# A change to a kernel

A Trainium2 kernel in Tile for eight cores. Each change is traced through the code before it is run; then its result is given, and at the end why.

## The inputs

From the reference program:

~~~python
kernel_name = 'mk_adaln_d1_jaxref_r8_7c14a1'
~~~

The reference program's inputs, by name, type and shape, before any split over the cores:

~~~text
L0_attn_x: bfloat16 [8, 512, 128]
L0_attn_A: bfloat16 [64, 64]
L0_attn_Bw: bfloat16 [64, 128]
L0_attn_Bb: bfloat16 [64]
L0_attn_Cw: bfloat16 [128, 64]
L0_attn_Cb: bfloat16 [128]
L0_attn_Dw: bfloat16 [128, 128]
L0_attn_Db: bfloat16 [128]
L0_attn_W_ih: bfloat16 [384, 128]
L0_attn_b_ih: bfloat16 [384]
L0_attn_W_hh: bfloat16 [384, 128]
L0_attn_b_hh: bfloat16 [384]
L0_attn_proj_w: bfloat16 [128, 128]
L0_attn_proj_b: bfloat16 [128]
L0_attn_gate_w: bfloat16 [2, 128]
L0_attn_gate_b: bfloat16 [2]
L0_ffn_gate_w: bfloat16 [8, 128]
L0_ffn_w1: bfloat16 [8, 128, 512]
L0_ffn_b1: bfloat16 [8, 512]
L0_ffn_w2: bfloat16 [8, 512, 128]
L0_ffn_b2: bfloat16 [8, 128]
L0_c: bfloat16 [8, 128]
L0_wmod: bfloat16 [128, 768]
~~~

## The kernel

This version passes the check below.

~~~python
from contextlib import ExitStack
from concourse import mybir
import concourse.bass as bass
from concourse.masks import make_identity
F32 = mybir.dt.float32
BF = mybir.dt.bfloat16
F16 = mybir.dt.float16
I32 = mybir.dt.int32
AF = mybir.ActivationFunctionType
ALU = mybir.AluOpType
AX = mybir.AxisListType
ET = mybir.EngineType
CORES = ("core_a", "core_b", "hbm")
T = 512
D = 128
NG = 12
WU = 48
C = 8
NJ = 32
TOL_G = 2.0 ** -3.5
TOL_S = 2.0 ** -3
def input_shard_spec():
    return {"L0_attn_x": (CORES, None, None), "L0_c": (CORES, None)}
def kernel(tc, ins, outs):
    nc = tc.nc
    out = outs[0]
    g = lambda n: ins["L0_attn_" + n]
    te, ve, se, gp, sy = nc.tensor, nc.vector, nc.scalar, nc.gpsimd, nc.sync
    with ExitStack() as ctx:
        cp = ctx.enter_context(tc.tile_pool(name="const", bufs=1))
        wk = ctx.enter_context(tc.tile_pool(name="work", bufs=2))
        pp = ctx.enter_context(tc.tile_pool(name="psum", bufs=1, space=bass.MemoryType.PSUM))
        def bank(tag, shape, dt=F32):
            return pp.tile(shape, dt, name=tag, tag=tag)
        def toks(i, off=0):
            lo = off + 256 * (i // 2) + i % 2
            return slice(lo, lo + 255, 2)
        def load(eng, name, shape, src):
            t = cp.tile(shape, BF, name=name)
            dst = t[:].rearrange("p (a b) d -> p a (b d)", b=2) if name == "x" else t[:]
            eng.dma_start(out=dst, in_=src)
            return t
        order = tc.manual_schedule(engines={ET.PE, ET.Activation, ET.DVE, ET.Pool})
        order.__enter__()
        zer = cp.tile([128, 4, 128], F16, name="zer")
        ve.memset(zer[:], 0.0)
        eps = cp.tile([128, 1], F32, name="eps")
        ve.memset(eps[:], 1e-5)
        x = load(sy, "x", [128, 4, D], ins["L0_attn_x"][0].rearrange("(a p b) d -> p a b d", p=128, b=2).rearrange("p a b d -> p a (b d)"))
        wmod = load(gp, "wmod", [128, 768], ins["L0_wmod"][:, :])
        wih = load(se, "wih", [128, 3, D], g("W_ih")[:, :].rearrange("(c p) d -> p c d", p=128))
        ccol = load(sy, "ccol", [128, 1], ins["L0_c"][0].unsqueeze(1))
        se.preload_act_table_set("natural_log_exp_and_others")
        whh = load(se, "whh", [128, 3, D], g("W_hh")[:, :].rearrange("(c p) d -> p c d", p=128))
        bih = load(sy, "bih", [1, 384], g("b_ih")[:].unsqueeze(0))
        bhh = load(sy, "bhh", [1, 384], g("b_hh")[:].unsqueeze(0))
        sBw = load(sy, "sBw", [64, D], g("Bw")[:, :])
        sA = load(sy, "sA", [64, 2, 64], g("A")[:, :].unsqueeze(1).to_broadcast([64, 2, 64]))
        bbr = load(sy, "bbr", [1, 2, 64], g("Bb")[:].unsqueeze(0).unsqueeze(0).to_broadcast([1, 2, 64]))
        idb = cp.tile([128, 128], BF, name="idb")
        make_identity(nc, idb[:])
        sDw = load(sy, "sDw", [128, D], g("Dw")[:, :])
        sPw = load(sy, "sPw", [128, D], g("proj_w")[:, :])
        sCw = load(sy, "sCw", [128, 2, 64], g("Cw")[:, :].unsqueeze(1).to_broadcast([128, 2, 64]))
        sgw = load(sy, "sgw", [2, D], g("gate_w")[:, :])
        cbr = load(sy, "cbr", [128, 1], g("Cb")[:].unsqueeze(1))
        dbr = load(sy, "dbr", [128, 1], g("Db")[:].unsqueeze(1))
        pbr = load(sy, "pbr", [128, 1], g("proj_b")[:].unsqueeze(1))
        gbr = load(sy, "gbr", [1, 2], g("gate_b")[:].unsqueeze(0))
        fgw = load(sy, "fgw", [8, D], ins["L0_ffn_gate_w"][:, :])
        b1r = load(sy, "b1r", [32, D], ins["L0_ffn_b1"][:, :].rearrange("e (c p) -> (e c) p", p=128))
        b2r = load(sy, "b2r", [8, D], ins["L0_ffn_b2"][:, :])
        w2 = load(sy, "w2", [128, 32, D], ins["L0_ffn_w2"][:, :, :].rearrange("e (c p) h -> p (e c) h", p=128))
        w1 = load(sy, "w1", [128, 8, 512], ins["L0_ffn_w1"][:, :, :].rearrange("e h f -> h e f"))
        ones = cp.tile([1, D], BF, name="ones")
        gp.memset(ones[:], 1.0)
        half = cp.tile([1, 1], BF, name="half")
        gp.memset(half[:], 0.5)
        idh = cp.tile([128, 128], F16, name="idh")
        gp.tensor_copy(idh[:], idb[:])
        atb = cp.tile([128, 128], BF, name="atb")
        gp.memset(atb[:], 0.0)
        bxp = cp.tile([128, WU + 256], F16, name="bxp")
        G = [cp.tile([128, T + 2], F16, name=f"G{i}") for i in range(2)]
        for t_ in G:
            gp.memset(t_[:, 0:2], 0.0)
        GL = G[(NG - 1) % 2]
        INJ = cp.tile([128, 4, 4, 128], F16, name="INJ")
        nw = cp.tile([128, 192], F16, name="nw")
        idf = cp.tile([128, 128], F32, name="idf")
        w8 = cp.tile([128, 8], F32, name="w8")
        oneb = cp.tile([128, 1], BF, name="oneb")
        nid = nw[:, 64:192]
        gp.memset(nw[:], 0.0)
        gp.tensor_scalar(nid, idh[:], -1.0, None, ALU.mult)
        gp.tensor_copy(idf[:], idb[:])
        gp.memset(oneb[:], 1.0)
        zt = [[cp.tile([128, 130], F16, name=f"z{j}_{q}") for q in range(2)] for j in range(4)]
        hT = cp.tile([128, T], F16, name="hT")
        wihT = cp.tile([128, 3, D], BF, name="wihT")
        whhT = cp.tile([128, 3, D], BF, name="whhT")
        bwT = cp.tile([128, 64], BF, name="bwT")
        oW = cp.tile([128, 3, D], F16, name="oW")
        cwT, dwT, pwT = oW[:, 0, :], oW[:, 1, :], oW[:, 2, :]
        gwT = cp.tile([128, 2], BF, name="gwT")
        fb_ = cp.tile([128, 40], F32, name="fb_")
        fgT, b1T = fb_[:, 0:8], fb_[:, 8:40]
        modc = cp.tile([128, 6], F32, name="modc")
        bcol = cp.tile([128, 7], F32, name="bcol")
        gcol = cp.tile([128, 2], F32, name="gcol")
        sgn = cp.tile([128, 2], F32, name="sgn")
        dg = cp.tile([128, 2, D], F16, name="dg")
        gbB = cp.tile([128, D], F32, name="gbB")
        on = cp.tile([128, 128], F16, name="on")
        gp.memset(on[:], 1.0)
        gx = cp.tile([128, 4, 2], F32, name="gx")
        ybr = cp.tile([1, 2, D], F16, name="ybr")
        w2g = cp.tile([128, 32, D], BF, name="w2g")
        b2g = cp.tile([8, D], F16, name="b2g")
        S = cp.tile([128, 256], F16, name="S")
        Sw = cp.tile([128, NJ], F16, name="Sw")
        Shi = cp.tile([128, 256], BF, name="Shi")
        Slo = cp.tile([128, 256], BF, name="Slo")
        st = cp.tile([128, 4, 6], F32, name="st")
        mv = cp.tile([128, 4, 2], F32, name="mv")
        sd = cp.tile([128, 4], F32, name="sd")
        rs = cp.tile([128, 4], F32, name="rs")
        xn = cp.tile([128, 4, D], F16, name="xn")
        csb = cp.tile([128, 1], F16, name="csb")
        cc_ = cp.tile([128, 3], F32, name="cc_")
        def keep_clock(n, tag="X3"):
            warm = bank(tag, [128, 512])
            for _ in range(n):
                te.matmul(warm[:], zer[:, 0, :], zer[:].rearrange("p a b -> p (a b)"), start=True, stop=True)
        keep_clock(6)
        wtp = bank("ZA", [128, 3, D], BF)
        for k in range(3):
            te.transpose(wtp[:, k, :], wih[:, k, :], idb[:])
        keep_clock(1)
        wtq = bank("s0", [128, 3, D], BF)
        for k in range(3):
            te.transpose(wtq[:, k, :], whh[:, k, :], idb[:])
        keep_clock(1)
        for i in range(4):
            ve.bn_stats(st[:, i, :], x[:, i, :])
        ve.tensor_scalar(cc_[:, 0:1], ccol[:], -80.0, None, ALU.max)
        for i in range(4):
            ve.bn_aggr(mv[:, i, :], st[:, i, :])
        se.activation(cc_[:, 1:2], cc_[:, 0:1], AF.Exp, scale=-1.0)
        se.activation(sd[:], mv[:, :, 1], AF.Ln, bias=eps[:])
        ve.tensor_copy(wihT[:, 0:2, :], wtp[:, 0:2, :])
        ve.tensor_scalar(cc_[:, 1:2], cc_[:, 1:2], 1.0, None, ALU.add)
        ve.tensor_copy(wihT[:, 2, :], wtp[:, 2, :])
        ve.reciprocal(cc_[:, 2:3], cc_[:, 1:2])
        ve.tensor_scalar(csb[:], ccol[:], cc_[:, 2:3], None, ALU.mult)
        se.activation(rs[:], sd[:], AF.Exp, scale=-0.5)
        se.preload_act_table_set("silu_and_others")
        mcp = bank("X0", [128, 16])
        for k, j in enumerate((1, 4, 0, 3, 2, 5)):
            te.matmul(mcp[:, k:k + 1], wmod[:, j * D:(j + 1) * D], csb[:, 0:1], start=True, stop=True)
        xtp = [bank(z_, [128, 256], F16) for z_ in ("ZB", "ZA")]
        for i in (3, 0, 1, 2):
            (gp if i == 3 else ve).tensor_scalar(xn[:, i, :], x[:, i, :], mv[:, i, 0:1], rs[:, i:i + 1], ALU.subtract, ALU.mult)
        for i in (0, 1, 2, 3):
            te.transpose(xtp[i // 2][:, i % 2 * D:(i % 2 + 1) * D], xn[:, i, :], idh[:])
        ve.tensor_scalar(modc[:, 0:2], mcp[:, 0:2], 1.0, None, ALU.add)
        ve.tensor_copy(modc[:, 2:6], mcp[:, 2:6])
        for j in range(4):
            for q in range(2):
                gp.memset(zt[j][q][:, 0:2], 0.0)
        for e in range(8):
            gp.memset(w8[:, e:e + 1], float(8 - e))
        mcq = bank("X1", [128, 16])
        one_, hf_ = ones[:, 0:1], half[:, 0:1]
        col = lambda row, q: row[:, q * D:(q + 1) * D]
        for k, (rows, wt) in enumerate((
                ((col(bih, 0), col(bhh, 0)), one_), ((col(bih, 1), col(bhh, 1)), one_), ((col(bih, 2),), one_),
                ((col(bhh, 2),), hf_), ((bbr[:].rearrange("o a b -> o (a b)"),), one_),
                ((col(bih, 0), col(bhh, 0)), hf_), ((col(bih, 1), col(bhh, 1)), hf_))):
            for m, row in enumerate(rows):
                te.matmul(mcq[:, k:k + 1], row, wt, start=m == 0, stop=m == len(rows) - 1)
        stp = bank("s1", [128, 128], BF)
        te.transpose(stp[:, 64:128], sBw[:], idb[0:64, 0:64])
        te.transpose(stp[:, 0:64], sA[:].rearrange("m a k -> m (a k)"), idb[0:64, 0:64])
        keep_clock(1)
        ile = lambda ap: ap.rearrange("d (q p) -> d p q", q=2)
        two = lambda ap: ap.rearrange("d (p q) -> d p q", q=2)
        ve.tensor_scalar(two(hT[:, 0:256]), ile(xtp[0][:]), modc[:, 0:1], modc[:, 2:3], ALU.mult, ALU.add)
        se.activation(two(hT[:, 256:512]), ile(xtp[1][:]), AF.Identity, bias=modc[:, 2:3], scale=modc[:, 0:1])
        se.copy(whhT[:, 0:2, :], wtq[:, 0:2, :])
        se.copy(bcol[:], mcq[:, 0:7])
        ve.tensor_copy(bwT[:], stp[:, 64:128])
        ve.tensor_copy(atb[0:64, 0:64], stp[0:64, 0:64])
        ve.tensor_copy(atb[64:128, 64:128], stp[64:128, 0:64])
        ve.tensor_scalar(whhT[:, 2, :], wtq[:, 2, :], 0.5, None, ALU.mult)
        for j in range(3):
            gp.tensor_copy(INJ[:, j, 0, :], bcol[:, 3:4].to_broadcast([128, 128]))
        state = [None]
        step_no = [-WU]
        live = {}
        last = []
        def ssm_pe():
            s = step_no[0]
            if s >= C:
                return
            if "ssm" not in live:
                live["ssm"] = bank("s1", [128, 2, NJ])
            p = live["ssm"][:, s % 2, :]
            i0 = WU + s
            te.matmul(p, idh[:], bxp[:, i0:i0 + 8 * (NJ - 1) + 1:8], start=True, stop=state[0] is None)
            if state[0] is not None:
                te.matmul(p, atb[:], state[0], start=False, stop=True)
            live["p"] = p
        def ssm_act():
            s = step_no[0]
            if s >= C:
                return
            step_no[0] += 1
            if s >= 0:
                o = S[:, s:s + 8 * (NJ - 1) + 1:8]
            elif s == -1:
                o = Sw[:]
            else:
                o = wk.tile([128, NJ], F16, name="ss")[:]
            last.append(se.activation(o, live["p"], AF.Silu))
            state[0] = o
        first = cp.tile([128, 2, 4, 128], F16, name="first")
        X = {}
        Z = [bank(z_, [128, 4, 128]) for z_ in ("ZA", "ZB")]
        U = {}
        NU = 4 * NG
        def unit(u):
            if u not in U:
                j = u % 4
                U[u] = {q: wk.tile([128, 128], F16, name=f"{q}{j}")[:] for q in ("tr", "tz", "zc", "pm", "nn")}
                U[u]["z"] = zt[j][(u // 4) % 2]
                if u < 4:
                    U[u]["tr"], U[u]["tz"] = first[:, 0, u, :], first[:, 1, u, :]
            return U[u]
        def zr(u, q):
            return Z[(u + 1 + q) % 2][:, 2 * ((u % 4) // 2) + q, :]
        def pe_inj(u):
            if 4 <= u < NU:
                if u % 4 not in X:
                    X[u % 4] = bank(f"X{u % 4}", [128, 2, 128])
                te.matmul(X[u % 4][:], idh[:], INJ[:, u % 4, 0:2, :], start=True, stop=False, skip_group_check=True)
        def keep_warm(u, n):
            for _ in range(n):
                te.matmul(X[u % 4][:], zer[:, 0, :], zer[:, 0:2, :], start=False, stop=False, skip_group_check=True)
        def pe_w(u):
            if 4 <= u < NU:
                k, j = u // 4, u % 4
                hp = G[(k - 1) % 2][:, 128 * j + 1:128 * j + 129]
                te.matmul(X[j][:, 1, :], whhT[:, 0, :], hp, start=False, stop=False, skip_group_check=True)
                te.matmul(X[j][:, 0, :], whhT[:, 2, :], hp, start=False, stop=True, skip_group_check=True)
        def pe_wz(u):
            if 4 <= u < NU:
                k, j = u // 4, u % 4
                hp = G[(k - 1) % 2][:, 128 * j + 1:128 * j + 129]
                te.matmul(zr(u, 0), idh[:], INJ[:, j, 2, :], start=True, stop=False, skip_group_check=True)
                te.matmul(zr(u, 0), whhT[:, 1, :], hp, start=False, stop=True, skip_group_check=True)
        def act_r(u):
            if 4 <= u < NU:
                j, t_ = u % 4, unit(u)
                se.activation(t_["tr"], X[j][:, 1, :], AF.Tanh, scale=0.5)
        def act_z(u):
            if 4 <= u < NU:
                j, t_ = u % 4, unit(u)
                se.activation(t_["tz"], zr(u, 0), AF.Tanh, scale=0.5)
        def pool_zc(u):
            if 0 <= u < NU:
                gp.tensor_scalar(unit(u)["zc"], unit(u)["tz"], -0.5, 0.5, ALU.mult, ALU.add)
        def pool_zz(u):
            if 0 <= u < NU:
                gp.tensor_scalar(unit(u)["z"][:, 2:130], unit(u)["tz"], 0.5, 0.5, ALU.mult, ALU.add)
        def dve_pm(u):
            if 4 <= u < NU:
                j, t_ = u % 4, unit(u)
                ve.scalar_tensor_tensor(t_["pm"], t_["tr"], 1.0, X[j][:, 0, :], ALU.add, ALU.mult)
            elif u < 4:
                ve.tensor_scalar(unit(u)["pm"], unit(u)["tr"], 1.0, bcol[:, 3:4], ALU.add, ALU.mult)
        def pe_injn(u):
            if 0 <= u < NU:
                te.matmul(zr(u, 1), idh[:], INJ[:, u % 4, 3, :], start=True, stop=False, skip_group_check=True)
        def pe_pm(u):
            if 0 <= u < NU:
                te.matmul(zr(u, 1), idh[:], unit(u)["pm"], start=False, stop=True, skip_group_check=True)
        def act_n(u):
            if 0 <= u < NU:
                last.append(se.activation(unit(u)["nn"], zr(u, 1), AF.Tanh))
        def dve_b(u):
            if 0 <= u:
                t_, lo = unit(u), 128 * (u % 4)
                ve.tensor_tensor(G[(u // 4) % 2][:, lo + 2:lo + 130], t_["zc"], t_["nn"], ALU.mult)
        def dve_scan(u):
            if 0 <= u:
                g_ = G[(u // 4) % 2][:, 128 * (u % 4) + 1:128 * (u % 4) + 130]
                ve.tensor_tensor_scan(g_, unit(u)["z"][:, 1:130], g_, 0.0, ALU.mult, ALU.add)
        flag = cp.tile([1, 1], I32, name="flag")
        def okays():
            gp.tensor_scalar(okb[:], okt[:], 1.0, None, ALU.is_le)
        def decide():
            tot = live["row"] = bank("X1", [128, 2 * D])
            for q in range(3):
                live["tot"] = te.matmul(tot[0:1, 0:1], okb[:, q:q + 1], oneb[:], start=q == 0, stop=q == 2)
            last.append(se.copy(flag[:], tot[0:1, 0:1]))
        def gate_row():
            tot = live["row"]
            te.matmul(tot[:, D:], on[:], dg[:, 1, :], start=True, stop=True)
            se.copy(gbB[:], tot[:, D:])
        extra = {}
        def later(n, f):
            extra.setdefault(n, []).append(f)
        gt = cp.tile([128, 4, 2], F32, name="gt")
        def prep(n):
            if n == 5:
                ve.tensor_scalar(dg[:, 0, :], idh[:], gcol[:, 0:1], None, ALU.mult)
            elif n == 6:
                ve.tensor_scalar(dg[:, 1, :], idh[:], gcol[:, 1:2], None, ALU.mult)
            elif n in (8, 10, 12):
                q = (n - 8) // 2
                if q == 0:
                    live["tw"] = bank("s0", [128, 512])
                w = (sCw[:].rearrange("f a s -> f (a s)"), sDw[:], sPw[:])[q]
                te.matmul(live["tw"][:, q * D:(q + 1) * D], w, dg[:, 0, :], start=True, stop=True)
            elif n == 14:
                tw = live["tw"]
                te.matmul(tw[:, 384:386], sgw[:], idb[0:2, 0:2], start=True, stop=True)
                te.matmul(tw[:, 386:394], fgw[:], idb[0:8, 0:8], start=True, stop=True)
                te.matmul(tw[:, 394:426], b1r[:], idb[0:32, 0:32], start=True, stop=True)
            elif n == 15:
                ve.tensor_copy(gwT[:], live["tw"][:, 384:386])
            elif n in (16, 17, 18):
                q = n - 16
                se.copy(oW[:, q, :], live["tw"][:, q * D:(q + 1) * D])
            elif n == 19:
                ve.tensor_copy(fb_[:], live["tw"][:, 386:426])
            elif n == 21:
                p = live["gp"] = bank("s0", [128, 512])
                gl = p[:, 0:8].rearrange("p (i k) -> p i k", i=4)
                te.matmul(gl, ones[:], gbr[:].unsqueeze(1).to_broadcast([1, 4, 2]), start=True, stop=False, skip_group_check=True)
                for i in range(4):
                    te.matmul(gl[:, i, :], hT[:, toks(i)], gwT[:], start=False, stop=True, skip_group_check=True)
            elif n == 22:
                p = live["gp"]
                te.matmul(p[0:1, 128:256], cbr[:], dg[:, 0, :], start=True, stop=False, skip_group_check=True)
                te.matmul(p[0:1, 128:256], dbr[:], dg[:, 0, :], start=False, stop=True, skip_group_check=True)
                te.matmul(p[0:1, 256:384], pbr[:], dg[:, 0, :], start=True, stop=True, skip_group_check=True)
            elif n == 24:
                se.activation(gt[:], live["gp"][:, 0:8].rearrange("p (i k) -> p i k", i=4), AF.Tanh, scale=0.5)
            elif n == 25:
                ve.tensor_scalar(gx[:], gt[:], 0.5, 0.5, ALU.mult, ALU.add)
                se.copy(ybr[:], live["gp"][0:1, 128:384].rearrange("p (a d) -> p a d", a=2))
            elif 29 <= n < 34:
                y0_part(n - 29)
        def after(later_, earlier):
            for e_ in earlier:
                tc.add_manual_dep(later_.ins, e_.ins.name, mybir.DependencyInfo(
                    mybir.DependencyClass.NoSync, mybir.DependencyReason.DATA), reason="table order")
        okt = cp.tile([128, 3], F32, name="okt")
        okb = cp.tile([128, 3], BF, name="okb")
        junk = cp.tile([128, 256], F16, name="junk")
        def seams():
            dsp = bank("s1", [128, NJ])
            te.matmul(dsp[:], idh[:], Sw[:], start=True, stop=False, skip_group_check=True)
            te.matmul(dsp[:, 1:NJ], nid, S[:, 7:8 * (NJ - 1):8], start=False, stop=False, skip_group_check=True)
            te.matmul(dsp[:, 0:1], nw[:, 0:128], S[:, 255:256], start=False, stop=True, skip_group_check=True)
            se.activation(junk[:, 0:NJ], dsp[:], AF.Square, scale=1.0 / TOL_S, accum_out=okt[:, 2:3])
        def change(h):
            a_, b_ = G[(NG - 2) % 2], G[(NG - 1) % 2]
            p = live.setdefault("chg", None) or bank("X0", [128, T])
            live["chg"] = p
            sl = slice(2 + 256 * h, 258 + 256 * h)
            te.matmul(p[:, 256 * h:256 * h + 256], idh[:], a_[:, sl], start=True, stop=False, skip_group_check=True)
            te.matmul(p[:, 256 * h:256 * h + 256], nid, b_[:, sl], start=False, stop=True, skip_group_check=True)
        def measure(h):
            se.activation(junk[:], live["chg"][:, 256 * h:256 * h + 256], AF.Square, scale=1.0 / TOL_G, accum_out=okt[:, h:h + 1])
        x1 = cp.tile([128, 4, D], F32, name="x1")
        t1s = cp.tile([128, 4, D], F32, name="t1s")
        def y0_part(k):
            if k == 0:
                live["y"] = bank("s0", [128, 4, D])
                te.matmul(live["y"][:], ones[:], ybr[:, 0:1, :].to_broadcast([1, 4, D]), start=True, stop=False, skip_group_check=True)
            else:
                te.matmul(live["y"][:, k - 1, :], hT[:, toks(k - 1)], dwT, start=False, stop=False, skip_group_check=True)
        def y1_half(hf, parts):
            rows = slice(64 * hf, 64 * hf + 64)
            for q in range(2):
                for p_ in parts:
                    te.matmul(live["y"][:, 2 * hf + q, :], p_[rows, q:256:2], oW[rows, 0, :], start=False, stop=p_ is parts[-1], skip_group_check=True)
        def y1_scale(i):
            ys = wk.tile([128, D], F32, name="ys")
            se.mul(ys[:], live["y"][:, i, :], gx[:, i, 0:1])
            live["t1s"] = gp.tensor_tensor(t1s[:, i, :], ys[:], x[:, i, :], ALU.add)
        def idle(n):
            if "idle" not in live:
                live["idle"] = bank("X2", [128, T])
            for _ in range(n):
                te.matmul(live["idle"][:], zer[:, 0, :], zer[:].rearrange("p a b -> p (a b)"), start=True, stop=True)
        def y2_bias():
            y2 = bank("s1", [128, 4, D])
            b = te.matmul(y2[:], ones[:], ybr[:, 1:2, :].to_broadcast([1, 4, D]), start=True, stop=False, skip_group_check=True)
            return y2
        def sp():
            if "sp" not in live and step_no[0] < C:
                live["sp"] = True
                ssm_pe()
        def sa():
            if live.pop("sp", None):
                ssm_act()
        gin = {k: bank(b_, [128, 2, 256]) for k, b_ in enumerate(("X2", "X3", "X0"))}
        def gate_in(k, h):
            te.matmul(gin[k][:, h, :], wihT[:, k, :], hT[:, 256 * h:256 * h + 256], start=True, stop=True)
        def first_gate(q, h):
            se.activation(first[:, q, 2 * h:2 * h + 2, :], gin[q][:, h, :].rearrange("p (s t) -> p s t", s=2),
                          AF.Tanh, scale=0.5, bias=bcol[:, 5 + q:6 + q])
        def inj_n(h):
            ve.tensor_scalar(INJ[:, 2 * h:2 * h + 2, 3, :], gin[2][:, h, :].rearrange("p (s t) -> p s t", s=2),
                             bcol[:, 2:3], None, ALU.add)
        def inj_rz(q, h):
            se.activation(INJ[:, 2 * h:2 * h + 2, 1 + q, :], gin[q][:, h, :].rearrange("p (s t) -> p s t", s=2),
                          AF.Identity, bias=bcol[:, q:q + 1])
        bp = bank("s0", [128, WU + 256])
        gate_in(0, 0)
        gate_in(2, 0)
        gate_in(1, 0)
        first_gate(0, 0)
        inj_n(0)
        first_gate(1, 0)
        keep_clock(1, "s1")
        gate_in(0, 1)
        gate_in(2, 1)
        pe_injn(0)
        pe_injn(1)
        dve_pm(0)
        dve_pm(1)
        pe_pm(0)
        pe_pm(1)
        gate_in(1, 1)
        ve.tensor_scalar(unit(0)["zc"], unit(0)["tz"], -0.5, 0.5, ALU.mult, ALU.add)
        inj_n(1)
        pool_zz(0)
        pool_zc(1)
        pool_zz(1)
        mg = modc[:, 4:6]
        gp.tensor_scalar(sgn[:], mg, 0.0, 2.0, ALU.is_ge, ALU.mult)
        gp.tensor_scalar(sgn[:], sgn[:], -1.0, None, ALU.add)
        gp.tensor_tensor(gcol[:], mg, sgn[:], ALU.mult)
        gp.tensor_scalar(gcol[:], gcol[:], 0.25, None, ALU.max)
        gp.tensor_tensor(gcol[:], gcol[:], sgn[:], ALU.mult)
        gp.tensor_copy(INJ[:, 3, 0, :], bcol[:, 3:4].to_broadcast([128, 128]))
        te.matmul(bp[:], bbr[:].rearrange("o a b -> o (a b)"), one_.to_broadcast([1, WU + 256]), start=True, stop=False, skip_group_check=True)
        te.matmul(bp[0:64, WU:], bwT[:], hT[:, 0:256], start=False, stop=True, skip_group_check=True)
        te.matmul(bp[64:128, :], bwT[:], hT[:, 256 - WU:512], start=False, stop=True, skip_group_check=True)
        te.matmul(bp[0:64, 0:WU], zer[:, 0, 0:64], zer[:, 0, 0:WU], start=True, stop=True, skip_group_check=True)
        keep_clock(1, "s1")
        first_gate(0, 1)
        act_n(0)
        act_n(1)
        first_gate(1, 1)
        inj_rz(0, 0)
        slot = [(act_r, 3), (pe_wz, 3), (pe_injn, 2), (dve_b, 0), (dve_pm, 2), (pool_zz, 2), (pe_pm, 2), (pe_inj, 4),
                (dve_scan, 0), (pool_zc, 2), (act_z, 3), (act_n, 2), (pe_w, 4)]
        steps_at = {0: [sp], 4: [sa], 10: [sp], 14: [sa], 21: [sp], 25: [sa], 31: [sp], 35: [sa]}
        for n in range(NU):
            if n < 4:
                two_ = n % 3 == 2
                if two_:
                    sp()
                    sa()
                if n != 1:
                    act_r(n + 3)
                    pe_wz(n + 3)
                if n > 1:
                    pe_injn(n + 2)
                if not two_ and n > 1:
                    sp()
                dve_b(n)
                if n <= 1:
                    pe_injn(n + 2)
                if n == 2:
                    dve_scan(n)
                dve_pm(n + 2)
                if not two_:
                    sa()
                pe_pm(n + 2)
                if n == 1:
                    act_r(4)
                    act_n(3)
                    se.copy(bxp[:], bp[:])
                    pe_wz(4)
                if n >= 2:
                    pe_inj(n + 4)
                prep(n)
                if n != 2:
                    dve_scan(n)
                pool_zc(n + 2)
                act_z(n + 3)
                pool_zz(n + 2)
                if two_:
                    sp()
                    sa()
                if n != 1:
                    act_n(n + 2)
                if n == 0:
                    inj_rz(1, 0)
                if n == 1:
                    inj_rz(0, 1)
                if n == 2:
                    inj_rz(1, 1)
                if n < 2:
                    pe_inj(n + 4)
                if 0 < n < 4:
                    keep_warm(n + 4, 1)
                pe_w(n + 4)
            else:
                for q, (f, ahead) in enumerate(slot + [(None, 0)]):
                    for h in steps_at.get(n % 3 * (len(slot) + 1) + q, ()):
                        h()
                    if f:
                        f(n + ahead)
                    if f is pe_inj:
                        prep(n)
            if n == NU - 7:
                change(0)
            if step_no[0] == C and "sp" not in live:
                step_no[0] += 1
                seams()
            if n == NU - 5:
                change(1)
                measure(0)
            if n == NU - 4:
                y1_half(0, [S])
                measure(1)
                y1_scale(0)
            if n == NU - 3:
                okays()
                y1_scale(1)
                decide()
                y1_half(1, [S])
                y1_scale(2)
                y1_scale(3)
                y2 = y2_bias()
                gate_row()
                idle(1)
        assert step_no[0] > C
        order.__exit__(None, None, None)
        xn2 = cp.tile([128, 4, D], F32, name="xn2")
        h2f = cp.tile([128, T], F32, name="h2f")
        h2b = cp.tile([128, T], BF, name="h2b")
        selw = cp.tile([128, 4, 8], F32, name="selw")
        sel16 = cp.tile([128, 4, 8], F16, name="sel16")
        acc = cp.tile([128, 4, D], F32, name="acc")
        mine = cp.tile([128, 4, D], BF, name="mine")
        every = [cp.tile([128, 8, 256], BF, name=f"every{q}") for q in range(2)]
        s2 = cp.tile([128, 4, 6], F32, name="s2")
        m2 = cp.tile([128, 4, 2], F32, name="m2")
        d2 = cp.tile([128, 4], F32, name="d2")
        r2 = cp.tile([128, 4], F32, name="r2")
        rot = [0]
        def ubank(shape, dt=F32):
            rot[0] += 1
            return bank(("X0", "X1", "X2", "s0", "s1", "X3")[rot[0] % 6], shape, dt)
        def fuse():
            mark = se.copy(junk[0:1, 0:1], GL[0:1, T + 1:T + 2])
            table = se.preload_act_table_set("natural_log_exp_and_others")
            after(table, [mark])
            for i in range(4):
                te.matmul(y2[:, i, :], GL[:, toks(i, 2)], pwT, start=False, stop=True, skip_group_check=True)
            warm = bank("X3", [128, T])
            for _ in range(6):
                te.matmul(warm[:], zer[:, 0, :], zer[:].rearrange("p a b -> p (a b)"), start=True, stop=True)
            return table
        h2p = []
        def skip(i):
            ve.scalar_tensor_tensor(x1[:, i, :], y2[:, i, :], gx[:, i, 1:2], t1s[:, i, :], ALU.mult, ALU.add)
        def stats(hf, table):
            hh = slice(2 * hf, 2 * hf + 2)
            for i in (2 * hf, 2 * hf + 1):
                ve.bn_stats(s2[:, i, :], x1[:, i, :])
            for i in (2 * hf, 2 * hf + 1):
                ve.bn_aggr(m2[:, i, :], s2[:, i, :])
            ln = se.activation(d2[:, hh], m2[:, hh, 1], AF.Ln, bias=eps[:])
            after(ln, [table])
            se.activation(r2[:, hh], d2[:, hh], AF.Exp, scale=-0.5)
        def normed(hf):
            h2p.append(bank(("ZA", "ZB")[hf], [128, 256]))
            for q in range(2):
                i = 2 * hf + q
                ve.tensor_scalar(xn2[:, i, :], x1[:, i, :], m2[:, i, 0:1], r2[:, i:i + 1], ALU.subtract, ALU.mult)
                te.transpose(h2p[hf][:, q * D:(q + 1) * D], xn2[:, i, :], idf[:])
            modulate(hf, h2b)
        def modulate(hf, dst):
            se.activation(dst[:, hf * 256:hf * 256 + 256], h2p[hf][:], AF.Identity, bias=modc[:, 3:4], scale=modc[:, 1:2])
        def gating():
            t8 = lambda nm: cp.tile([128, 4, 8], F32, name=nm)
            t1_ = lambda nm: cp.tile([128, 4], F32, name=nm)
            bc = lambda v: v[:].unsqueeze(2).to_broadcast([128, 4, 8])
            lp = ubank([128, 4, 8])
            for i in range(4):
                te.matmul(lp[:, i, :], h2f[:, i * D:(i + 1) * D], fgT, start=True, stop=True)
            mx, sm, ew, em = (t1_(q) for q in ("mx", "sm", "ew", "em"))
            dl, ex, eq, oh = (t8(q) for q in ("dl", "ex", "eq", "oh"))
            ve.tensor_reduce(mx[:], lp[:], AX.X, ALU.max)
            ve.tensor_tensor(dl[:], lp[:], bc(mx), ALU.subtract)
            se.activation(ex[:], dl[:], AF.Exp)
            ve.scalar_tensor_tensor(eq[:], dl[:], 0.0, w8[:].unsqueeze(1).to_broadcast([128, 4, 8]), ALU.is_ge, ALU.mult)
            ve.tensor_reduce(em[:], eq[:], AX.X, ALU.max)
            ve.tensor_tensor(oh[:], eq[:], bc(em), ALU.is_equal)
            ve.tensor_reduce(sm[:], ex[:], AX.X, ALU.add)
            ve.reciprocal(ew[:], sm[:])
            ve.tensor_tensor(selw[:], oh[:], bc(ew), ALU.mult)
            ve.tensor_copy(sel16[:], selw[:])
        swT = cp.tile([8, T], F16, name="swT")
        def bias_2():
            swp = ubank([8, T], F16)
            for i in range(4):
                te.transpose(swp[:, i * D:(i + 1) * D], sel16[:, i, :], idh[:])
            se.copy(swT[:], swp[:])
        def bias_2b():
            b2p = ubank([128, 4, D])
            for i in range(4):
                te.matmul(b2p[:, i, :], swT[:, i * D:(i + 1) * D], b2g[:], start=True, stop=True)
            ve.tensor_tensor(acc[:], b2p[:], acc[:], ALU.add)
        def up(e, i0, ni, on_dve):
            hid = wk.tile([128, 4, D * ni], BF, name=f"hid{ni}", bufs=2)
            for c in range(4):
                u = ubank([128, D * ni])
                te.matmul(u[:], w1[:, e, c * D:(c + 1) * D], h2b[:, i0 * D:(i0 + ni) * D], start=True, stop=True)
                col = b1T[:, 4 * e + c:4 * e + c + 1]
                if c in on_dve:
                    ve.tensor_scalar(hid[:, c, :], u[:], col, 0.0, ALU.add, ALU.max)
                else:
                    se.activation(hid[:, c, :], u[:], AF.Relu, bias=col)
            return e, i0, ni, hid
        flip = [0]
        def down(e, i0, ni, hid):
            flip[0] ^= 1
            o = bank(("ZA", "ZB")[flip[0]], [128, ni, D])
            for q in range(ni):
                for c in range(4):
                    te.matmul(o[:, q, :], hid[:, c, q * D:(q + 1) * D], w2g[:, 4 * e + c, :], start=c == 0, stop=c == 3)
            return e, i0, ni, o
        def add(e, i0, ni, o):
            dst = mine if e == 7 else acc
            src = x1 if e == 0 else acc
            for q in range(ni):
                i = i0 + q
                ve.scalar_tensor_tensor(dst[:, i, :], o[:, q, :], selw[:, i, e:e + 1], src[:, i, :], ALU.mult, ALU.add)
        def send(hf):
            with tc.collective(replica_groups=[list(range(8))], shared_outs=[every[hf][:]], sems=1) as cc:
                (recv,) = cc.sems
                cc.remote_dma_broadcast_einops(every[hf][:], mine[:, 2 * hf:2 * hf + 2, :].rearrange("p n d -> p (n d)"),
                                               remote_sem=recv, repeat="R p f -> S p R f")
                cc.wait_inc(recv, 16, acquire=[every[hf][:]])
            sy.dma_start(out=out[:, hf * 256:hf * 256 + 256, :].rearrange("r (p n) d -> p r (n d)", p=128),
                         in_=every[hf][:])
        fr = nc.values_load(flag[0:1, 0:1], min_val=0, max_val=384)
        with tc.If(fr < 384):
            fb = cp
            bxf = fb.tile([64, T], F32, name="bxf")
            pb = bank("s0", [64, T])
            te.matmul(pb[:], bwT[:], hT[:], start=True, stop=True)
            ve.tensor_scalar(bxf[:], pb[:], bcol[0:64, 4:5], None, ALU.add)
            atf = fb.tile([64, 64], F32, name="atf")
            ve.tensor_copy(atf[:], atb[0:64, 0:64])
            wf = fb.tile([128, 3, D], F32, name="wf")
            ve.tensor_copy(wf[:], whhT[:])
            IC = fb.tile([128, 4, T], F16, name="IC")
            for q in range(4):
                ve.tensor_copy(IC[:, q, :].rearrange("p (s t) -> p s t", s=4), INJ[:, :, q, :])
            hs = fb.tile([64, 1], F32, name="hs")
            ve.memset(hs[:], 0.0)
            hr = fb.tile([128, 1], F32, name="hr")
            ve.memset(hr[:], 0.0)
            Sf = fb.tile([64, T], F32, name="Sf")
            with tc.For_i(0, T) as t:
                at = bass.ds(t, 1)
                cin = fb.tile([128, 4], F32, name="cin")
                ve.tensor_copy(cin[:], IC[:, :, at].rearrange("p a o -> p (a o)"))
                bx1 = fb.tile([64, 1], F32, name="bx1")
                ve.tensor_copy(bx1[:], bxf[:, at])
                pu = bank("X1", [64, 1])
                te.matmul(pu[:], atf[:], hs[:], start=True, stop=True)
                pg = bank("ZA", [128, 4])
                for k in range(3):
                    te.matmul(pg[:, k:k + 1], wf[:, k, :], hr[:], start=True, stop=True)
                se.activation(hs[:], pu[:], AF.Silu, bias=bx1[:])
                ve.tensor_copy(Sf[:, at], hs[:])
                pre = fb.tile([128, 3], F32, name="pre")
                ve.tensor_tensor(pre[:, 0:1], pg[:, 0:1], cin[:, 1:2], ALU.add)
                ve.tensor_tensor(pre[:, 1:2], pg[:, 1:2], cin[:, 2:3], ALU.add)
                ve.tensor_tensor(pre[:, 2:3], pg[:, 2:3], cin[:, 0:1], ALU.add)
                tg = fb.tile([128, 2], F32, name="tg")
                se.activation(tg[:], pre[:, 0:2], AF.Tanh, scale=0.5)
                nv = fb.tile([128, 1], F32, name="nv")
                ve.scalar_tensor_tensor(nv[:], tg[:, 0:1], 1.0, pre[:, 2:3], ALU.add, ALU.mult)
                nt = fb.tile([128, 1], F32, name="nt")
                se.activation(nt[:], nv[:], AF.Tanh, bias=cin[:, 3:4])
                zz = fb.tile([128, 1], F32, name="zz")
                ve.tensor_scalar(zz[:], tg[:, 1:2], 0.5, 0.5, ALU.mult, ALU.add)
                df = fb.tile([128, 1], F32, name="df")
                ve.tensor_tensor(df[:], hr[:], nt[:], ALU.subtract)
                ve.scalar_tensor_tensor(hr[:], df[:], zz[:], nt[:], ALU.mult, ALU.add)
                ve.tensor_copy(GL[:, bass.ds(t + 2, 1)], hr[:])
            fhi = fb.tile([64, T], BF, name="fhi")
            ve.tensor_copy(fhi[:], Sf[:])
            flo = fb.tile([64, T], BF, name="flo")
            ve.tensor_tensor(flo[:], Sf[:], fhi[:], ALU.subtract)
            for o, i_ in ((Shi, fhi), (Slo, flo)):
                ve.tensor_copy(o[0:64, :], i_[:, 0:256])
                sy.dma_start(out=o[64:128, :], in_=i_[:, 256:512])
            for k in range(5):
                y0_part(k)
            for i in range(4):
                if i % 2 == 0:
                    y1_half(i // 2, [Shi, Slo])
                y1_scale(i)
        order = tc.manual_schedule(engines={ET.PE, ET.Activation, ET.DVE, ET.Pool})
        order.__enter__()
        table = fuse()
        skip(0)
        skip(1)
        stats(0, table)
        skip(2)
        skip(3)
        normed(0)
        stats(1, table)
        for e in range(8):
            after(gp.tensor_tensor(w2g[:, 4 * e:4 * e + 4, :], w2[:, 4 * e:4 * e + 4, :],
                                   gbB[:].unsqueeze(1).to_broadcast([128, 4, D]), ALU.mult), [live["t1s"]])
        gp.tensor_tensor(b2g[:], b2r[:], gbB[0:8, :], ALU.mult)
        steps = [(0, 0, 2, (1,)), (0, 2, 2, (1,))] + [(e, 0, 4, (2,)) for e in range(1, 6)] + [
            (6, 0, 2, (2,)), (7, 0, 2, (1, 3)), (6, 2, 2, (2,)), (7, 2, 2, (1, 3))]
        hids, outs_ = [], []
        for k, st_ in enumerate(steps):
            hids.append(up(*st_))
            if k == 0:
                normed(1)
                for hf in range(2):
                    modulate(hf, h2f)
                gating()
            if k >= 1:
                outs_.append(down(*hids[k - 1]))
                if k == 2:
                    bias_2()
                if k == 3:
                    bias_2b()
                add(*outs_[k - 1])
                if steps[k - 1][:2] == (7, 0):
                    order.__exit__(None, None, None)
                    send(0)
                    order = tc.manual_schedule(engines={ET.PE, ET.Activation, ET.DVE, ET.Pool})
                    order.__enter__()
        add(*down(*hids[-1]))
        order.__exit__(None, None, None)
        send(1)
~~~

## The check

Each version is built for the chip and then run in the instruction-level simulator with its race detector on. The run must end, and the outputs must be finite and agree with the reference within bounds. A version can fail by a data race, a semaphore race, a deadlock, NaN or inf, wrong values, a read of memory that it has not written, or a refusal by the build. The simulator fills memory that was never written with NaN and refuses most reads of bytes that still belong to an earlier tile. Tile gives a tile its slot at its first write; tiles of one tag take their slots in the order in which the code first writes them, while other ready work may be reordered; a deadlock over slots is found when the kernel is built.

## Change 1, to the kernel above

~~~diff
--- before.py
+++ after.py
@@ -300,14 +300,14 @@
         def okays():
             gp.tensor_scalar(okb[:], okt[:], 1.0, None, ALU.is_le)
         def decide():
-            tot = live["row"] = bank("X1", [128, 2 * D])
+            tot = bank("X1", [1, 1])
             for q in range(3):
                 live["tot"] = te.matmul(tot[0:1, 0:1], okb[:, q:q + 1], oneb[:], start=q == 0, stop=q == 2)
             last.append(se.copy(flag[:], tot[0:1, 0:1]))
         def gate_row():
-            tot = live["row"]
-            te.matmul(tot[:, D:], on[:], dg[:, 1, :], start=True, stop=True)
-            se.copy(gbB[:], tot[:, D:])
+            tot = bank("X1", [128, D])
+            te.matmul(tot[:], on[:], dg[:, 1, :], start=True, stop=True)
+            se.copy(gbB[:], tot[:])
         extra = {}
         def later(n, f):
             extra.setdefault(n, []).append(f)
@@ -528,21 +528,19 @@
                 seams()
             if n == NU - 5:
                 change(1)
-                measure(0)
             if n == NU - 4:
                 y1_half(0, [S])
+                y2 = y2_bias()
+                measure(0)
                 measure(1)
-                y1_scale(0)
             if n == NU - 3:
                 okays()
+                decide()
+                y1_scale(0)
                 y1_scale(1)
-                decide()
                 y1_half(1, [S])
                 y1_scale(2)
                 y1_scale(3)
-                y2 = y2_bias()
-                gate_row()
-                idle(1)
         assert step_no[0] > C
         order.__exit__(None, None, None)
         xn2 = cp.tile([128, 4, D], F32, name="xn2")
@@ -567,6 +565,7 @@
             after(table, [mark])
             for i in range(4):
                 te.matmul(y2[:, i, :], GL[:, toks(i, 2)], pwT, start=False, stop=True, skip_group_check=True)
+            gate_row()
             warm = bank("X3", [128, T])
             for _ in range(6):
                 te.matmul(warm[:], zer[:, 0, :], zer[:].rearrange("p a b -> p (a b)"), start=True, stop=True)
~~~

### Trace

1. Hunks in order.
 - `decide`: `tot` becomes a private `bank("X1", [1, 1])`, no longer stored in `live["row"]`.
 - `gate_row`: opens its own X1 tile `[128, D]`, with whole-tile matmul and copy to `gbB`.
 - Loop tail: `measure(0)` moves from n=43 to n=44; `y2_bias()` (tag s1) moves from n=45 to n=44; `y1_scale(0)` moves from n=44 to n=45, after `decide()`, which now precedes `y1_scale(1)`; `gate_row()` and `idle(1)` (X2) leave the loop.
 - `fuse`: `gate_row()` runs after the four y2 matmuls and before the X3 warm matmuls.

2. Is X1 free when `decide` writes it at n=45? `X[1]` serves unit 45 last: `pe_w(45)` at n=41, `act_r(45)` at n=42, `dve_pm(45)` at n=43. All precede n=45 in code. A `[1, 1]` fp32 tile is padded to a bank, and `tot[0:1, 0:1]` covers it. `okb[:, q:q+1]` against `oneb` gives one by one. Closed by the n=43 `dve_pm`.

3. Does anything still want `live["row"]`? Only the old `gate_row` read it. `live["idle"]` is used only inside `idle`. No dangling name. X2's last tile then is `X[2]`, read last by `dve_pm(46)` at n=44, before any `ubank` use.

4. X1 after that: `tot` is last read by `se.copy(flag[:], ...)`. The fallback takes `pu = bank("X1", [64, 1])` inside its loop, then `gate_row`'s tile in `fuse`, then `ubank`, whose first call has rot=1 and so X1. First writes keep code order: tot, pu, gate tile, `u`. The first `up` matmul waits for `se.copy(gbB[:], tot[:])`, which waits only for an earlier PE matmul. No loop of waits.

5. Are the s1 contents done before y2 opens at n=44? Count the SSM steps, 56 in all. n=0 and n=1 give none, n=2 gives two, n=3 one, n=4 and n=5 one each: 5 after n=5. Each three trips give four, so n=6..41 gives 48: 53. At n=42, one step ends and one `sp` stays open; at n=43 `sa` at 14 closes it (55), and 21/25 finish the 56th. Then `step_no[0] == C` with "sp" popped, so `seams()` runs at n=43. Its Square reads `dsp`. `y2_bias()` at n=44 comes later in code, its first write waiting for that Square on ACT, which depends on nothing later on PE. Closed.

6. Does y2 survive to `fuse`? After n=44 nothing takes tag s1: the fallback uses s0, X1 and ZA. `start=True` clears bits in s1's bank only, and the later y2 matmuls with `start=False` find their bits set by the bias matmul, as the Trainium skill states for accumulation. `ybr` was written at n=25. The closure `y2` is assigned in the loop before `fuse` is called.

7. `measure(0)` at n=44 reads the X0 tile after `change(1)` wrote its other half at n=43. ACT reads follow PE writes on one tile, tracked; column 0 of `okt` is written before `okays()` at n=45. `seams` wrote column 2. All three columns exist before `is_le`.

8. n=45 waits: Pool `okays`; PE `decide`; ACT flag copy, `y1_scale(0)`, `y1_scale(1)`; PE `y1_half(1)` into the same s0 bank; ACT scales 2 and 3. Could y1_half(1) and the scales wait on each other? Scales 0 and 1 need `y1_half(0)` from n=44 and the flag copy, whose matmuls precede `y1_half(1)` on PE. `ys` has two slots; the third waits for Pool's first add, queued after `okays`. The chain only runs forward.

9. `gbB`: written in `fuse` now. First readers are the `w2g` multiplies and `b2g`, coded after `fuse()`. `dg[:, 1, :]` was written at n=6 and `on` is constant; neither is rewritten. `after(..., [live["t1s"]])` still names an earlier add. The copy runs after the `natural_log_exp_and_others` preload; copy is in every set, per the Trainium skill, and the passing code copies `swT` under it too.

10. Order inside `fuse`: mark and table on ACT need `GL`; the PE y2 matmuls need `GL` and `pwT`; then the gate matmul, then ACT's copy. `skip` reads y2 on DVE in bank s1, while the gate is in X1: different banks. No ACT instruction before the gbB copy needs PE work placed after it.

11. Weighing: the arithmetic is unchanged and only order and tile ownership move. The riskiest access is the early y2 write in s1, closed by `seams()` falling at n=43; next is `gbB` in `fuse`, closed by its place before the `w2g` loop. The forecast is a pass.

Verdict before the run: it passes the check (chance of passing: 94 in 100).

### Result

The version passed the check.

## Why change 1 passed

A near version deadlocked:

~~~text
concourse.bass_interp.DeadlockException: Deadlock detected!
Tile X1_1652 (needed by I-1617, BassTileConditionalBlock from kernel.py::658) is waiting for a slot of tag 'X1' (without tag= or offset=, a tile's tag is its name) of pool 'psum' (bufs=1); all of that tag's slots are held by X1_1565.
If the tiles on a line above must be live at the same time, raise bufs= for their tag or give some of them another tag.
Core 0, ins I-1712, InstTensorCopy from kernel.py::563 deadlocked waiting for instruction I-1675, InstTensorCopy from kernel.py::704 to complete in instruction I-1712
[cut]
~~~

From that version to this one:

~~~diff
--- before.py
+++ after.py
@@ -301,12 +301,12 @@
             gp.tensor_scalar(okb[:], okt[:], 1.0, None, ALU.is_le)
         def decide():
-            tot = live["row"] = bank("X1", [128, 2 * D])
+            tot = bank("X1", [1, 1])
             for q in range(3):
                 live["tot"] = te.matmul(tot[0:1, 0:1], okb[:, q:q + 1], oneb[:], start=q == 0, stop=q == 2)
             last.append(se.copy(flag[:], tot[0:1, 0:1]))
         def gate_row():
-            tot = live["row"]
-            te.matmul(tot[:, D:], on[:], dg[:, 1, :], start=True, stop=True)
-            se.copy(gbB[:], tot[:, D:])
+            tot = bank("X1", [128, D])
+            te.matmul(tot[:], on[:], dg[:, 1, :], start=True, stop=True)
+            se.copy(gbB[:], tot[:])
         extra = {}
         def later(n, f):
~~~

The place most likely to break is tag `X1`, which has one slot. The new `gate_row()` call in `fuse` is coded after the `tc.If(fr < 384)` block, and that block takes `pu = bank("X1", [64, 1])`.

This version opens two X1 tiles. `tot = bank("X1", [1, 1])` is last read by `se.copy(flag[:], tot[0:1, 0:1])`, before the block. `tot = bank("X1", [128, D])` is opened after it. The lifetimes run in sequence: flag tile, `pu`, gate tile, then `ubank`'s X1.

The near version kept one tile, `live["row"] = bank("X1", [128, 2 * D])`, for both uses. Its last read, `se.copy(gbB[:], tot[:, D:])`, came after the block. The block waited for the slot while the tile's last reader stood behind the block. The message shows this: `X1_1652`, needed by `BassTileConditionalBlock`, waits for a slot held by `X1_1565`. That can only be the row tile: `pu` is the block's only X1 tile, and the row tile is the only X1 tile first written before the block and still used after it. Its I-1712 line is likely a consequence.

The deciding rule, that a tile whose last use has to wait for a block cannot yield its only slot to that block, follows from the message together with the printed code. The original kernel had the shared tile too, but called `gate_row()` in the loop, before the block.

The trace in hindsight. Step 4 decided it: it lists first writes as tot, pu, gate tile, `u`. The near version had no separate gate tile, so its row tile had to outlive `pu`.

Step 6 is false in "After n=44 nothing takes tag s1". `ubank` rotates through s1: its fourth call, `c = 3` of the first `up`, takes it. y2 is safe because `skip(3)` is coded earlier.

Step 4's "waits only for an earlier PE matmul" is also false: on ACT's FIFO queue the gbB copy also stands behind `mark` and the table load, hence behind `GL`. No loop follows.

The 56 steps recount correctly, with `seams()` at n=43. The pass settles the trace's doubts in step 11 on s1 and `gbB` for the simulator; no chip run is shown.

To carry over. When a use of a PSUM tile is moved past a conditional block and has to wait for that block, check whether the block takes the same tag with `bufs=1`; if so, the tile's last read must come before the block, or the later use needs a tile of its own opened after it, or, as the message says, raise `bufs=` for the tag or give one of the tiles another tag.
